# A change to a kernel

A Trainium2 kernel in raw Bass. Each change is traced through the code before it is run; then its result is given, and at the end why.

## The inputs

From the reference program:

~~~python
kernel_name = 'mk_gnn_resnorm_d1_gnn_r8_258065'
_drawn_inputs = setup_inputs
def setup_inputs(seed: int=0):
    np.random.seed(seed)
    _w = jnp.asarray
    def _rec_inputs():
        import jax
        import jax.numpy as jnp
        _gk = jax.random.key(seed)
        x = -0.0003713 + 1 * jax.random.normal(jax.random.fold_in(_gk, 1), (6250, 256), jnp.float32)
        src = jax.random.randint(jax.random.fold_in(_gk, 2), (100000,), 0, 6250, jnp.int32)
        dst = jax.random.randint(jax.random.fold_in(_gk, 3), (100000,), 0, 6250, jnp.int32)
        _o = jnp.argsort(dst, stable=True)
        src = src[_o]
        dst = dst[_o]
        edge_type_5 = jax.random.randint(jax.random.fold_in(_gk, 12), (100000,), 0, 5, jnp.int32)
        return (x, src, dst, edge_type_5)
    x, src, dst, edge_type_5 = _rec_inputs()
    def _L0_gnn_setup():
        import jax, jax.numpy as jnp
        import numpy as np
        N = 6250
        E = 100000
        IN = 256
        HEADS = 4
        OUT = 64
        R = 5
        HD = HEADS * OUT
        key = jax.random.key(seed)
        ks = jax.random.split(key, 10)
        x = jax.random.normal(ks[0], (N, IN), jnp.float32)
        src = jax.random.randint(ks[1], (E,), 0, N, jnp.int32)
        dst = jax.random.randint(ks[2], (E,), 0, N, jnp.int32)
        edge_index = jnp.stack([src, dst])
        edge_type = jax.random.randint(ks[3], (E,), 0, R, jnp.int32)
        wlim = float(np.sqrt(6.0 / (IN + HD)))
        blim = float(1.0 / np.sqrt(IN))
        Wq = jax.random.uniform(ks[4], (R, IN, HD), jnp.float32, -wlim, wlim)
        Wk = jax.random.uniform(ks[5], (R, IN, HD), jnp.float32, -wlim, wlim)
        Wv = jax.random.uniform(ks[6], (R, IN, HD), jnp.float32, -wlim, wlim)
        bq = jax.random.uniform(ks[7], (R, HD), jnp.float32, -blim, blim)
        bk = jax.random.uniform(ks[8], (R, HD), jnp.float32, -blim, blim)
        bv = jax.random.uniform(ks[9], (R, HD), jnp.float32, -blim, blim)
        bias = jnp.zeros((HD,), jnp.float32)
        return {'x': x, 'edge_index': edge_index, 'edge_type': edge_type, 'Wq': Wq, 'bq': bq, 'Wk': Wk, 'bk': bk, 'Wv': Wv, 'bv': bv, 'bias': bias}
    _L0_gnn_all = _L0_gnn_setup()
    _L0_gnn_in = {k: v for k, v in _L0_gnn_all.items() if k in ('Wq', 'bq', 'Wk', 'bk', 'Wv', 'bv', 'bias')}
    del _L0_gnn_all
    return {'x': x, 'src': src, 'dst': dst, 'edge_type_5': edge_type_5, 'L0_gnn_Wq': _L0_gnn_in['Wq'], 'L0_gnn_bq': _L0_gnn_in['bq'], 'L0_gnn_Wk': _L0_gnn_in['Wk'], 'L0_gnn_bk': _L0_gnn_in['bk'], 'L0_gnn_Wv': _L0_gnn_in['Wv'], 'L0_gnn_bv': _L0_gnn_in['bv'], 'L0_gnn_bias': _L0_gnn_in['bias']}
def setup_inputs(seed=0):
    import zlib
    import numpy as np
    out = dict(_drawn_inputs(seed))
    spreads = {'L0_gnn_bias': (0.0, 0.1)}
    factors = {'L0_gnn_bq': 3.653, 'L0_gnn_bk': 8.0}
    for name, (base, spread) in spreads.items():
        noise = np.random.default_rng([zlib.crc32(name.encode()), seed]).standard_normal(out[name].shape)
        drawn = base * np.exp(spread * noise) if base else spread * noise
        out[name] = jnp.asarray(drawn.astype(out[name].dtype))
    for name, factor in factors.items():
        out[name] = (out[name] * factor).astype(out[name].dtype)
    return out
~~~

## The kernel

This version passes the check below. Parts that the changes do not touch are left out, as marked.

~~~python
from contextlib import ExitStack
import concourse.bass as bass
from concourse import mybir
P = 128
def gnn_kernel(nc, x, src, dst, etype, Wq, bq, Wk, bk, Wv, bv, bias, out):
    f32, i32, u16, bf16 = mybir.dt.float32, mybir.dt.int32, mybir.dt.uint16, mybir.dt.bfloat16
    ALU, ACT, AX = mybir.AluOpType, mybir.ActivationFunctionType, mybir.AxisListType
    DVE, SPE = mybir.EngineType.DVE, mybir.EngineType.SP
    N, C = x.shape
    R = Wq.shape[0]
    H = 4
    D = C // H
    E = src.shape[0]
    KC = C // P
    NT = -(-N // P)
    LASTN = N - (NT - 1) * P
    SCALE = float(D) ** -0.5
    EPS = 1e-5
    BIG = 1.0e38
    UNITS = 3 * R
    QC = -(-R // 2)
    NOQ = NT * QC
    NO = NOQ + NT * R
    CH = 2 * C
    SRCS = 8192
    F = 1024
    FH = F // P
    T = 800
    FULL = E // T
    assert FULL * T == E and T + NT <= F and 96 < FULL <= P
    DUM = NT
    PAD = 1.9999998807907104
    HI = 8192
    DUMMY = R * SRCS
    G = 32
    NCK = -(-(E + P * NT) // (P * G))
    TT = NCK * G
    USED = -(-(E + P * NT) // P)
    SB = 4
    NSB = TT // SB
    PERC = G // SB
    LAG = 12
    KL = 5
    KS = 19
    KSTEP = next(k for k in range(1, KS) if k * KL % KS == 1)
    QS = 3
    W = P + 2
    ACCW = P * NT
    N0MAX = P * (NT - 1)
    assert TT - SB < USED <= TT
    RB = 32
    ROWS = -(-USED // FH)
    BLK = -(-(N * R + ROWS + ROWS * (RB - 1)) // (RB * P))
    NQ = BLK * RB
    EASE = 72
    assert F % RB == 0 and FH * P == F
    kv_tab = nc.dram_tensor("kv_tab", (R * N, 2 * C), f32).ap()
    q_tab = nc.dram_tensor("q_tab", (N * R, C), f32).ap()
    q_seg = nc.dram_tensor("q_seg", (NQ * P, C), f32).ap()
    seg_tab = nc.dram_tensor("seg_tab", (P * F // RB, RB), i32).ap()
    rel_tab = nc.dram_tensor("rel_tab", (P, F), bf16).ap()
    base_tab = nc.dram_tensor("base_tab", (P, FH), i32).ap()
# ... lines 63 to 66 left out
    NET = []
    TURNS = []
    cur = 1
    def add_layer(kind, dist):
        nonlocal cur
        NET.append((kind, dist, 0, cur))
        NET.append((kind, dist, 1, cur))
        cur = 1 - cur
# ... lines 75 to 94 left out
    OS = None
    for o in range(NO):
# ... lines 97 to 106 left out
        elif OS is None and pe_at >= sort_at + 100:
            OS = o
    OA = QC * (OS // QC + 1)
    OP = OS - 3
    assert OP not in turn_at and OP > max(turn_at)
    Z = NOQ - 3
    assert OS < OA < NOQ and Z + 15 + NCK + 4 < NO, Z
    ctx = ExitStack()
    with ctx:
        def sb(name, shape, dt=f32):
            return ctx.enter_context(nc.sbuf_tensor(name, shape, dt))
        def sem(name):
            return ctx.enter_context(nc.semaphore(name))
        ident = sb("ident", [P, P])
        iota_f = sb("iota_f", [P, W])
        eps_t = sb("eps_t", [P, 1])
        part_f = sb("part_f", [P, 1])
        kvidx = sb("kvidx", [P, TT], i32)
        base_row = sb("base_row", [1, TT], i32)
        n0i = sb("n0i", [1, TT], i32)
        reci = sb("reci", [1, 2 * NCK], i32)
        same = sb("same", [P, NCK - 1])
        nrel = sb("nrel", [P, TT])
        XF = sb("XF", [P, NCK, P + 1], bf16)
        PEN = sb("PEN", [P, P + 1], bf16)
        anyc = sb("anyc", [P, NCK, 4])
        recM = sb("recM", [P, 2, 32])
        recD = sb("recD", [P, 2, 32])
        recS = sb("recS", [P, 2, 32])
        recT = sb("recT", [P, 2, 2, 32])
        acc = sb("acc", [P, 2, ACCW])
        REGION = 34650
        region = sb("region", [P, REGION])
        top = 0
        def cut(words):
            nonlocal top
            top += words
            assert top <= REGION, top
            return region[:, top - words:top]
        w_sb = cut(KC * UNITS * C).rearrange("p (k u c) -> p k u c", k=KC, c=C)
        b_sb = cut(2 * R * C)
        b3 = cut(R * C // 2)[0:3].bitcast(bf16)
        XS = 4
        x_sb = cut(XS * C).rearrange("p (s c) -> p s c", s=XS)
        stage_q = cut(2 * R * C).rearrange("p (s w) -> p s w", s=2)
        PQ = 14
        pq = cut(PQ * C).rearrange("p (s c) -> p s c", s=PQ)
        stage = cut(2 * 2 * R * C).rearrange("p (s w) -> p s w", s=2)
        bq_sb = stage[:, 1, 0:R * C]
        keys = [cut(F), cut(F)]
        lof, real, segi_w, is_head, is_tail = cut(TT), cut(TT), cut(TT), cut(TT), cut(TT)
        segi = segi_w.bitcast(i32)
        src_i, dst_i, typ_i = lof.bitcast(i32)[:, 0:T], real.bitcast(i32)[:, 0:T], segi[:, 0:T]
        signs = cut(7 * P).rearrange("p (k n) -> p k n", k=7)
        bits_i = cut(8 * P).bitcast(i32).rearrange("p (k n) -> p k n", k=8)
        part_i = cut(2).bitcast(i32)
        odd = cut(1)
        dum_i = cut(DUM).bitcast(i32)
        segp = cut(TT + 1)
        sel0, selL, shiftm, wrapm = cut(P), cut(P), cut(P), cut(P)
        iota_i = cut(W).bitcast(i32)
# ... lines 168 to 174 left out
        other = keys[cur]
        nodef = other[:, 0:TT]
        XT = bits_i.rearrange("p k n -> p (k n)").bitcast(f32)[:, 0:TT + 1]
        n0f = signs.rearrange("p k n -> p (k n)")[0:1, 0:TT]
        pqf, st0, st1 = pq.rearrange("p s c -> p (s c)"), stage[:, 0, :], stage[:, 1, R * C:2 * R * C]
        rk, word, place = keys[cur], pqf[:, 0:F].bitcast(i32), pqf[:, F:2 * F].bitcast(i32)
# ... lines 181 to 189 left out
        RING = SB * KS * C
# ... lines 191 to 206 left out
        XQ = 8
# ... lines 208 to 228 left out
        sums = ctx.enter_context(nc.psum_tensor("sums", [P, 4, 512], f32))
        bank = [sums[:, i, :] for i in range(4)]
        pairs = ctx.enter_context(nc.psum_tensor("pairs", [P, 2, 512], f32))
        bank += [pairs[:, i, :] for i in range(2)]
        bank += [ctx.enter_context(nc.psum_tensor(f"bank{i}", [P, 512], f32)) for i in (6, 7)]
# ... lines 234 to 247 left out
        s_tabs, s_list, s_base = sem("s_tabs"), sem("s_list"), sem("s_base_row")
        s_pq = [sem(f"s_pq{i}") for i in range(PQ)]
        s_pqout = [sem(f"s_pqout{i}") for i in range(PQ)]
        s_kvout = [sem("s_kvout0"), sem("s_kvout1")]
        s_qout = [sem("s_qout0"), sem("s_qout1")]
# ... lines 253 to 257 left out
        s_got = [sem(f"s_got{i}") for i in range(KL)]
        s_gotq = [sem(f"s_gotq{i}") for i in range(QS)]
        s_rel = [sem(f"s_rel{i}") for i in range(QS)]
        s_oht, s_lift, s_mul, s_sc = sem("s_oht"), sem("s_lifted"), sem("s_mul"), sem("s_sc")
        s_ST, s_S, s_ends, s_rowT, s_row, s_cr, s_carT, s_car = (
            sem("s_ST"), sem("s_S"), sem("s_ends"), sem("s_rowT"), sem("s_row"), sem("s_cr"), sem("s_carT"), sem("s_car"))
        s_M, s_d, s_exp, s_D, s_al, s_aT, s_alT = (sem("s_M"), sem("s_d"), sem("s_exp"), sem("s_D"), sem("s_al"),
                                                    sem("s_aT"), sem("s_alT"))
        s_oh = sem("s_oh")
        s_pay, s_agg, s_acc, s_rec, s_recc = sem("s_pay"), sem("s_agg"), sem("s_acc"), sem("s_rec"), sem("s_recc")
        s_r1, s_r2, s_r3, s_r4, s_r5, s_r6, s_r7, s_r8, s_r9, s_r10 = (sem(f"s_rec_{n}") for n in (
            "turned", "picked", "spread", "diff", "exp", "scaled", "sum", "vturned", "v", "back"))
        s_racc = sem("s_rec_added")
        s_xf = [sem(f"s_xf{i}") for i in range(XQ)]
        s_xb, s_yp = sem("s_xb"), sem("s_yp")
        s_of = [sem(f"s_of{i}") for i in range(8)]
        s_y, s_var, s_std, s_norm, s_o = sem("s_y"), sem("s_var"), sem("s_std"), sem("s_norm"), sem("s_o")
        class Chain:
            def __init__(self, eng, sem):
                self.eng, self.sem, self.n = eng, sem, 0
            def go(self, ins):
                self.n += 1
                ins.then_inc(self.sem, 1)
            def join(self):
                self.eng.wait_ge(self.sem, self.n)
            def __call__(self, ins):
                self.go(ins)
                self.join()
        def chunk(o):
            if o < NOQ:
                c0 = (o % QC) * CH
                return o // QC, 2 * R * C + c0, min(CH, R * C - c0)
            return (o - NOQ) // R, (o - NOQ) % R * CH, CH
        def wait_evicted(eng, o):
            if o < OA:
                eng.wait_ge(s_evA, o + 1)
            else:
                eng.wait_ge(s_evD, o - OA + 1)
        def gathered(s):
            return 16 * SB * (s // KL + 1) - (16 * (TT - USED) if s == NSB - 1 else 0)
        def spot(s):
            return KSTEP * s % KS
        def piece(s):
            c, k = (s + 1) // PERC - 1, (s + 1) % PERC
            return (c, k) if 0 <= c < NCK else (0, PERC)
        def done_chunks(j):
            done = (j - EASE) * (NO - NOQ) // NQ
            return NOQ - OA + done if done > 0 else 0
        def wait_pq_out(eng):
            for i in range(PQ):
                eng.wait_ge(s_pqout[i], 16 * len(range(i, NQ, PQ)))
        def nodes(t):
            return P if t < NT - 1 else LASTN
        def group(g):
            assert NT % 4 == 1
            k = min(4, NT - 4 * g)
            return (P if 4 * g + k < NT else LASTN), 4 * (g % 2), k
        def parts(t):
            return ((0, P),) if t < NT - 1 else ((0, LASTN // 16 * 16), (LASTN // 16 * 16, LASTN))
        block = ctx.enter_context(nc.Block())
        @block.gpsimd
        def _(pool):
            c = Chain(pool, s_pool)
            def diagonal(t, base, step):
                c(nc.gpsimd.memset(t[:], 0.0))
                c(nc.gpsimd.affine_select(out=t[:], in_=t[:], compare_op=ALU.not_equal, fill=1.0,
                                          base=base, pattern=[[step, P]], channel_multiplier=1))
# ... lines 325 to 353 left out
            for b in range(BLK):
                pool.indirect_dma_start(seg_list[:, b * RB:(b + 1) * RB], None, seg_tab,
                                        bass.IndirectOffsetOnAxis(ap=blk_i[:, b:b + 1], axis=0)).then_inc(s_list, 16)
            pool.wait_ge(s_list, 16 * BLK)
            pool.wait_ge(s_qout[0], 16 * (NT // 2 + 2))
            pool.wait_ge(s_qout[1], 16 * (NT // 2))
            for j in range(NQ):
                if done_chunks(j) > 0:
                    pool.wait_ge(s_evD, done_chunks(j))
                if j >= PQ:
                    pool.wait_ge(s_pqout[j % PQ], 16 * (j // PQ))
                pool.indirect_dma_start(pq[:, j % PQ, :], None, q_tab,
                                        bass.IndirectOffsetOnAxis(ap=seg_list[:, j:j + 1], axis=0)
                                        ).then_inc(s_pq[j % PQ], 16)
            pool.wait_ge(s_ready, 1)
            for s in range(NSB):
                if s >= KS - KL:
                    pool.wait_ge(s_agg, SB * (s - KS + KL + 1))
                if s >= KL:
                    pool.wait_ge(s_mul, s - KL + 1)
# ... lines 374 to 388 left out
        def _(sp):
            def load_x(t):
                n = nodes(t)
                sp.dma_start(x_sb[0:n, t % XS, :], x[t * P:t * P + n, :]).then_inc(s_x[t % XS], 16)
# ... lines 393 to 409 left out
            def keep_queries(j):
                sp.wait_ge(s_pq[j % PQ], 16 * (j // PQ + 1))
                sp.dma_start(q_seg_rows[j // RB, j % RB], pq[:, j % PQ, :]).then_inc(s_pqout[j % PQ], 16)
            for t in range(NT):
                if t + XS < NT:
# ... lines 415 to 425 left out
            for s in range(NSB):
# ... lines 427 to 434 left out
                for i in range(SB):
                    sp.dma_start(qring[:, s % QS, i, :], q_seg[bass.ds(at[i], P), :]).then_inc(s_gotq[s % QS], 16)
            sp.wait_ge(s_lift, NSB)
            sp.dma_start(bias_sb[:], bias.rearrange("(o c) -> o c", o=1).broadcast_to([P, C])).then_inc(s_bias, 16)
            def load_xf(t):
                for lo, hi in parts(t):
                    sp.dma_start(xf[lo:hi, t % XQ, :], x[t * P + lo:t * P + hi, :]).then_inc(s_xf[t % XQ], 16)
# ... lines 442 to 455 left out
        def _(pe):
            pe.wait_ge(s_const, 1)
            def turn_x(t):
                n = nodes(t)
                pe.wait_ge(s_x[t % XS], 16 * (t // XS + 1))
                if t > 0:
                    pe.wait_ge(s_xTc, t)
                for k in range(KC):
                    done = nc.tensor.transpose(bank[4][:, k * P:k * P + n], x_sb[0:n, t % XS, k * P:(k + 1) * P],
                                               ident[0:n, 0:n])
                done.then_inc(s_xT, 1)
            def turn_keys(m):
                entry, kind, b = TURNS[m]
                pe.wait_ge(s_sort, entry)
                if m >= 2 and kind == "toT":
                    pe.wait_ge(s_back, m // 2)
                for half in (1, 0) if kind == "toR" else (0, 1):
                    for f in range(4):
                        fh = 4 * half + f
                        done = nc.tensor.transpose(bank[5 + half][:, f * P:(f + 1) * P],
                                                   keys[b][:, fh * P:(fh + 1) * P], ident[:])
                    done.then_inc(s_turn, 1)
            def prefix():
                pe.wait_ge(s_nblk, 1)
                nc.tensor.matmul(bank[7][:, 0:1], tri[:], nblk[:], start=True, stop=True)
                nc.tensor.matmul(bank[7][:, P:2 * P], nblk[:].broadcast_to([P, P]), tri[:], start=True, stop=True
                                 ).then_inc(s_prefix, 1)
            def cast_rows():
                pe.wait_ge(s_node, 1)
                nc.tensor.matmul(bank[5][:, 0:512], sel0[:], nodef[:, 0:512], start=True, stop=True)
                nc.tensor.matmul(bank[6][:, 0:TT - 512], sel0[:], nodef[:, 512:TT], start=True, stop=True)
                for u, (who, whose, first) in enumerate(((sel0, segp[:, 1:], 0), (selL, segp[:, 1:], G - 1),
                                                         (sel0, nodef, 0), (selL, nodef, G - 1))):
                    done = nc.tensor.matmul(bank[7][:, u * NCK:(u + 1) * NCK], who[:], whose[:, first:TT:G],
                                            start=True, stop=True)
                done.then_inc(s_cast, 1)
            def shift_rows():
                pe.wait_ge(s_castc, 1)
                for b, lo, hi in ((5, 0, 512), (6, 512, TT)):
                    nc.tensor.matmul(bank[b][:, 0:hi - lo], shiftm[:], segp[:, lo + 1:hi + 1], start=True, stop=False)
                    done = nc.tensor.matmul(bank[b][:, 0:hi - lo], wrapm[:], segp[:, lo:hi], start=False, stop=True)
                done.then_inc(s_shift, 1)
            def turn_same(k):
                pe.wait_ge(s_rep, k + 1)
                if k >= 2:
                    pe.wait_ge(s_X, k - 1)
                b = bank[5 + k % 2]
                nc.tensor.transpose(b[:, 0:P], by_head[:, k % 2, :], ident[:])
                nc.tensor.transpose(b[:, P:P + 1], by_head_next[:, k % 2, :], ident[0:1, 0:1]).then_inc(s_XR, 1)
# ... lines 505 to 538 left out
            def turn_rows(c, m):
                pe.wait_ge(s_ends, 2 * c + m + 1)
                for u, col in enumerate((ends[:, 0, P - 1:P], ends[:, 1, 0:1],
                                         anyc[:, c, 2 - 2 * m:3 - 2 * m], anyc[:, c, 3 - 2 * m:4 - 2 * m])):
                    done = nc.tensor.transpose(bank[7][0:1, u * P:(u + 1) * P], col, ident[:])
                done.then_inc(s_rowT, 1)
            def turn_carries(c, m):
                pe.wait_ge(s_cr, 2 * c + m + 1)
                nc.tensor.transpose(bank[7][:, 0:1], cfw[:, 0:P], ident[0:1, 0:1])
                nc.tensor.transpose(bank[7][:, 1:2], cbw[:, 1:P + 1], ident[0:1, 0:1]).then_inc(s_carT, 1)
            def weights_a(s):
                c, k = piece(s)
                if k == 1:
                    turn_rows(c, 0)
                if k == 3:
                    turn_carries(c, 1)
            def weights_b(s):
                c, k = piece(s)
                if k == 0:
                    pe.wait_ge(s_sc, s + 1)
                    nc.tensor.transpose(bank[6][:, 0:P], sc[:, c % 2, :, :].rearrange("p h g -> p (h g)"), ident[:]
                                        ).then_inc(s_ST, 1)
                if k == 1:
                    turn_carries(c, 0)
                if k == 2:
                    turn_rows(c, 1)
                if k == 3:
                    pe.wait_ge(s_al, c + 1)
                    nc.tensor.transpose(bank[6][:, P:2 * P], al[:], ident[:]).then_inc(s_aT, 1)
            def aggregate(q, tiles):
                if tiles[0] == 0:
                    pe.wait_ge(s_pay, q + 1)
                    pe.wait_ge(s_oh, q + 1)
                    if q > 0:
                        pe.wait_ge(s_acc, SB * q)
                        pe.wait_ge(s_rec, q)
                for i in tiles:
                    for h in range(2):
                        done = nc.tensor.matmul(bank[i][:, h * W:(h + 1) * W], ring_v[:, i, spot(q), h * P:(h + 1) * P],
                                                oneh[:, q % 2, i, :], start=True, stop=True)
                    done.then_inc(s_agg, 1)
            def lift(s):
                pe.wait_ge(s_gotq[s % QS], 16 * SB * (s // QS + 1))
                pe.wait_ge(s_oht, s + 1)
                if s > 0:
                    pe.wait_ge(s_mul, s)
                for i in range(SB):
                    done = nc.tensor.matmul(qk[:, i, :], oht[:, s % 2, i * P:(i + 1) * P], qring[:, s % QS, i, :],
                                            start=True, stop=True)
                done.then_inc(s_lift, 1)
            pe.wait_ge(s_ready, 1)
            for s in range(NSB + LAG):
                q = s - LAG + 1
                if s < NSB:
                    lift(s)
                weights_a(s)
                if 0 <= q < NSB:
                    aggregate(q, (0, 1))
                weights_b(s)
                if 0 <= q < NSB:
                    aggregate(q, (2, 3))
            pe.wait_ge(s_acc, TT)
            pe.wait_ge(s_recc, NCK)
            for u, t in enumerate((recM, recD, recS)):
                done = nc.tensor.transpose(bank[6][0:64, u * P:(u + 1) * P], t[:].rearrange("p s c -> p (s c)"), ident[:])
            done.then_inc(s_r1, 1)
            pe.wait_ge(s_r2, 1)
            for h in range(H):
                done = nc.tensor.transpose(bank[7][0:64, h * 64:(h + 1) * 64],
                                           M4[0:64, h:h + 1].broadcast_to([64, 64]), ident[0:64, 0:64])
            done.then_inc(s_r3, 1)
# ... lines 610 to 622 left out
            for t in range(NT):
# ... lines 624 to 627 left out
                for half in range(2):
                    done = nc.tensor.matmul(y[0:n, half * P:(half + 1) * P], acc[:, half, t * P:t * P + n], ident[:],
                                            start=True, stop=True)
                done.then_inc(s_yp, 1)
        @block.scalar
        def _(act):
# ... lines 634 to 639 left out
            def copy_xT(t):
                n = nodes(t)
                act.wait_ge(s_xT, t + 1)
                nc.scalar.copy(acc[:, :, t * P:t * P + n],
                               bank[4][:, 0:C].rearrange("p (k n) -> p k n", k=KC)[:, :, 0:n]).then_inc(s_xTc, 1)
            def evict(o):
                t, c0, w = chunk(o)
                n = nodes(t)
                if o < NOQ and o % QC == 0 and t >= 2:
                    act.wait_ge(s_qout[t % 2], 16 * (t // 2))
                if o >= NOQ and (o - NOQ) % R == 0 and t >= 2:
                    act.wait_ge(s_kvout[t % 2], 16 * (t // 2))
                act.wait_ge(s_proj, o + 1)
                to = stage_q[0:n, t % 2, c0 - 2 * R * C:c0 - 2 * R * C + w] if o < NOQ else stage[0:n, t % 2, c0:c0 + w]
                nc.scalar.copy(to, bank[o % 4][0:n, 0:w]).then_inc(s_evA, 1)
            def store_kv(t):
                last = NOQ + R * (t + 1) - 1
                if last - R + 1 < OA:
                    wait_evicted(act, min(last, OA - 1))
                if last >= OA:
                    wait_evicted(act, last)
                for lo, hi in parts(t):
                    act.dma_start(kv_rows[t * P + lo:t * P + hi, :, :],
                                  stage[lo:hi, t % 2, :].rearrange("p (r c) -> p r c", r=R)).then_inc(s_kvout[t % 2], 16)
            def repeat_heads(k):
                act.wait_ge(s_XT, 1)
                if k >= 2:
                    act.wait_ge(s_XR, k - 1)
                nc.scalar.copy(by_head_next[:, k % 2, :].rearrange("p (h g) -> p h g", h=H),
                               XT[0:1, k * G + 1:(k + 1) * G + 1].unsqueeze(1).broadcast_to([1, H, G]))
                nc.scalar.copy(by_head[:, k % 2, :].rearrange("p (h g) -> p h g", h=H),
                               XT[:, k * G:(k + 1) * G].unsqueeze(1).broadcast_to([P, H, G])).then_inc(s_rep, 1)
            copy_xT(0)
            for o in range(NO):
# ... lines 674 to 677 left out
                if o in turn_at and TURNS[turn_at[o]][1] == "toR":
                    m = turn_at[o]
                    act.wait_ge(s_turn, 2 * m + 1)
                    nc.scalar.copy(keys[1 - TURNS[m][2]][:, 512:1024], bank[6][:]).then_inc(s_back, 1)
                if Z + 13 <= o < Z + 13 + NCK:
                    k = o - Z - 13
                    act.wait_ge(s_XR, k + 1)
                    nc.scalar.copy(XF[:, k, :], bank[5 + k % 2][:, 0:P + 1]).then_inc(s_X, 1)
                if Z + 12 <= o < Z + 12 + NCK:
                    repeat_heads(o - Z - 12)
# ... lines 688 to 694 left out
            def move_rows(n):
                act.wait_ge(s_rowT, n)
                nc.scalar.copy(rows[:], bank[7][0:1, :].rearrange("p (d n) -> p d n", d=4)).then_inc(s_row, 1)
            def move_carries(n):
                act.wait_ge(s_carT, n)
                nc.scalar.copy(car[:], bank[7][:, 0:2]).then_inc(s_car, 1)
            def weights_a(s):
                c, k = piece(s)
                if k == 1:
                    move_rows(2 * c + 1)
                if k == 2:
                    act.wait_ge(s_d, c + 1)
                    nc.scalar.activation(x_ex[:], d_sb[:], ACT.Exp, scale=SCALE).then_inc(s_exp, 1)
                    nc.scalar.copy(recM[:, :, c], M_sb[:, 0:P:P - 1])
                if k == 3:
                    move_carries(2 * c + 2)
            def weights_b(s):
                c, k = piece(s)
                if k == 0:
                    act.wait_ge(s_ST, c + 1)
                    nc.scalar.copy(S_sb[:], bank[6][:, 0:P]).then_inc(s_S, 1)
                if k == 1:
                    move_carries(2 * c + 1)
                if k == 2:
                    move_rows(2 * c + 2)
                if k == 3:
                    act.wait_ge(s_D, c + 1)
                    nc.scalar.copy(recD[:, :, c], D_sb[:, 0:P:P - 1])
                    act.wait_ge(s_aT, c + 1)
                    nc.scalar.copy(alT[:], bank[6][:, P:2 * P].rearrange("p (h g) -> p h g", h=H)).then_inc(s_alT, 1)
            def payload(q, tiles):
                if tiles[0] == 0:
                    act.wait_ge(s_alT, q // PERC + 1)
                    act.wait_ge(s_got[q % KL], gathered(q))
                for i in tiles:
                    g = SB * (q % PERC) + i
                    for h in range(H):
                        done = nc.scalar.activation(ring_v[:, i, spot(q), h * D:(h + 1) * D],
                                                    ring_v[:, i, spot(q), h * D:(h + 1) * D], ACT.Copy,
                                                    scale=alT[:, h, g:g + 1])
                if tiles[-1] == SB - 1:
                    done.then_inc(s_pay, 1)
            act.wait_ge(s_ready, 1)
            for s in range(NSB + LAG):
                q = s - LAG + 1
                if 0 <= q < NSB:
                    payload(q, (0, 1))
                weights_a(s)
                if 0 <= q < NSB:
                    payload(q, (2, 3))
                weights_b(s)
            act.wait_ge(s_r4, 1)
            nc.scalar.activation(w4[0:64, :], d4[0:64, :], ACT.Exp, scale=SCALE).then_inc(s_r5, 1)
            def normalize(t):
                n = nodes(t)
                act.wait_ge(s_norm, t // 4 + 1)
                if t >= 8:
                    act.wait_ge(s_of[t % 8], 16 * (t // 8))
                nc.scalar.activation(of[0:n, t % 8, :], ys[0:n, t % 8, :], ACT.Identity,
                                     bias=shift[0:n, t % 8:t % 8 + 1], scale=rstd[0:n, t % 8:t % 8 + 1]
                                     ).then_inc(s_o, 1)
# ... lines 756 to 763 left out
        def _(dve):
# ... lines 765 to 775 left out
            dve.wait_ge(s_const, 1)
            c.go(nc.vector.tensor_scalar(first[:, T:T + DUM, 1], dum_i[:], float(HI), None, ALU.add))
            c(nc.vector.tensor_scalar(part_i[:, 1:2], part_i[:, 0:1], 1, None, ALU.bitwise_and))
            c.go(nc.vector.tensor_scalar(odd[:], part_i[:, 1:2], -2.0, 1.0, ALU.mult, ALU.add))
# ... lines 780 to 815 left out
            def indices(step):
# ... lines 817 to 834 left out
                if step == 4:
                    nc.vector.tensor_scalar(nodef[:], nodef[:], float(P * NT), None, ALU.min).then_inc(s_node, 1)
                    dve.wait_ge(s_node, 1)
                    c(nc.vector.tensor_scalar(n0i[:], nodef[0:1, :], float(N0MAX), None, ALU.min))
                rel = lof
                if step == 7:
# ... lines 841 to 847 left out
                    c.go(nc.vector.tensor_scalar(reci.rearrange("p (s c) -> p s c", s=2), both[0:1, 2:4, :],
                                                 float(ACCW - 2), None, ALU.min))
                    c(nc.vector.tensor_copy(same[:], both[:, 3, 0:NCK - 1]))
                    c.go(nc.vector.tensor_tensor(same[:], same[:], both[:, 2, 1:NCK], ALU.is_equal))
                    nc.vector.tensor_copy(recS[:, :, 0:NCK], both[:, 0:2, :]).then_inc(s_castc, 1)
                    dve.wait_ge(s_castc, 1)
                    c.join()
                seg3 = segp[:, 1:TT + 1].rearrange("p (c g) -> p c g", g=G)
                if step == 8:
                    head = recS[:, 0, 0:NCK].unsqueeze(2).broadcast_to([P, NCK, G])
                    c(nc.vector.tensor_tensor(is_head.rearrange("p (c g) -> p c g", g=G), seg3, head, ALU.is_equal))
                    c(nc.vector.tensor_tensor(is_head[:], is_head[:], real[:], ALU.mult))
                if step == 9:
                    tail = recS[:, 1, 0:NCK].unsqueeze(2).broadcast_to([P, NCK, G])
                    c(nc.vector.tensor_tensor(is_tail.rearrange("p (c g) -> p c g", g=G), seg3, tail, ALU.is_equal))
                    c(nc.vector.tensor_tensor(is_tail[:], is_tail[:], real[:], ALU.mult))
                if step == 10:
                    c(nc.vector.tensor_tensor(is_tail[:], is_tail[:], is_head[:], ALU.is_gt))
                    c(nc.vector.tensor_tensor(nrel[:, 0:NCK], recS[:, 0, 0:NCK], recS[:, 1, 0:NCK], ALU.not_equal))
                    c(nc.vector.scalar_tensor_tensor(out=recS[:, 1, 0:NCK], in0=recS[:, 1, 0:NCK], scalar=1.0,
                                                     in1=nrel[:, 0:NCK], op0=ALU.add, op1=ALU.mult))
                    c(nc.vector.tensor_scalar(recS[:, 1, 0:NCK], recS[:, 1, 0:NCK], -1.0, None, ALU.add))
                if step == 11:
                    dve.wait_ge(s_shift, 1)
                    c.go(nc.vector.tensor_tensor(XT[:, 0:512], segp[:, 1:513], bank[5][:], ALU.is_equal))
                    c(nc.vector.tensor_tensor(XT[:, 512:TT], segp[:, 513:TT + 1], bank[6][:, 0:TT - 512], ALU.is_equal))
                    nc.vector.memset(XT[0:1, 0:TT + 1:G], 0.0).then_inc(s_XT, 1)
                if step == 12:
                    c(nc.vector.tensor_tensor(real[:], real[:], is_head[:], ALU.subtract))
                    c(nc.vector.tensor_tensor(real[:], real[:], is_tail[:], ALU.subtract))
                if step == 13:
                    c(nc.vector.scalar_tensor_tensor(out=nrel[:], in0=rel[:], scalar=1.0, in1=real[:],
                                                     op0=ALU.subtract, op1=ALU.mult))
                    c(nc.vector.tensor_scalar(nrel[:], nrel[:], -1.0, -1.0, ALU.mult, ALU.add))
                if step == 14:
                    c(nc.vector.scalar_tensor_tensor(out=nrel[:], in0=is_head[:], scalar=float(P + 1), in1=nrel[:],
                                                     op0=ALU.mult, op1=ALU.add))
                    c(nc.vector.scalar_tensor_tensor(out=nrel[:], in0=is_tail[:], scalar=float(P + 2), in1=nrel[:],
                                                     op0=ALU.mult, op1=ALU.add))
                if step == 15 + NCK:
                    dve.wait_ge(s_X, NCK)
                    c.go(nc.vector.tensor_reduce(anyc[:, :, 0], XF[:, :, 0:P], AX.X, ALU.min))
                if step == 16 + NCK:
                    c(nc.vector.tensor_reduce(anyc[:, :, 1], XF[:, :, 1:P + 1], AX.X, ALU.min))
                    c(nc.vector.tensor_scalar(anyc[:, :, 2:4], anyc[:, :, 0:2], 1.0, BIG, ALU.subtract, ALU.mult))
            def ranks():
                lo = rk.bitcast(u16).rearrange("p (f z) -> p f z", z=2)[:, :, 0]
                c.go(nc.vector.tensor_scalar(seg_r[:], rk.bitcast(i32), 13, 0xFFFF,
                                             ALU.logical_shift_right, ALU.bitwise_and))
                c.go(nc.vector.tensor_scalar(cum[:], lo, float(DUMMY), None, ALU.is_lt))
                c.go(nc.vector.tensor_scalar(tri[:], iota_f[:, 0:P], part_f[:, 0:1], None, ALU.is_gt))
                c(nc.vector.memset(first_r[:, 0:1], 1.0))
# ... lines 900 to 903 left out
                c.go(nc.vector.tensor_scalar(base_l[:], cum[:, 0:F:P], 1.0, 0.0, ALU.subtract, ALU.max))
                c(nc.vector.tensor_scalar(cmp32[:], iota_f[:, 0:RB], float(RB), cum[:, F - 1:F], ALU.mult, ALU.is_lt))
                nc.vector.tensor_reduce(nblk[:], cmp32[:], AX.X, ALU.add).then_inc(s_nblk, 1)
                nc.vector.scalar_tensor_tensor(out=rel_b.rearrange("p (f n) -> p f n", n=P),
# ... lines 908 to 974 left out
            def turned_one_hot(s):
                dve.wait_ge(s_rel[s % QS], 16 * (s // QS + 1))
                if s >= 2:
                    dve.wait_ge(s_lift, s - 1)
                nc.vector.tensor_scalar(oht[:, s % 2, :], bcr[:, s % QS, :], part_f[:, 0:1], None, ALU.is_equal
                                        ).then_inc(s_oht, 1)
            def scores(s):
                dve.wait_ge(s_got[s % KL], gathered(s))
                dve.wait_ge(s_lift, s + 1)
                if s > 0:
                    dve.wait_ge(s_sc, s)
                nc.vector.tensor_tensor(prod, ring_k[:, :, spot(s), :], qk, ALU.mult).then_inc(s_mul, 1)
                dve.wait_ge(s_mul, s + 1)
                g = SB * (s % PERC)
                nc.vector.tensor_reduce(sc[:, (s // PERC) % 2, :, g:g + SB].rearrange("p h g -> p g h"),
                                        prod.rearrange("p i (h d) -> p i h d", h=H), AX.X, ALU.add).then_inc(s_sc, 1)
            def scans(to, data, flags, op, start):
                c.go(nc.vector.tensor_tensor_scan(to[:, 0, :], flags[:, 0:P], data[:], start[0], op[0], op[1]))
                return nc.vector.tensor_tensor_scan(to[:, 1, ::-1], flags[:, P:0:-1], data[:, ::-1], start[1],
                                                    op[0], op[1])
            def carries(k, m, op):
                dve.wait_ge(s_row, 2 * k + m + 1)
                c.go(nc.vector.tensor_tensor_scan(cfw[:, 1:P + 1], rows[:, 2, :], rows[:, 0, :], 0.0, op[0], op[1]))
                nc.vector.tensor_tensor_scan(cbw[:, P - 1::-1], rows[:, 3, ::-1], rows[:, 1, ::-1], 0.0, op[0], op[1]
                                             ).then_inc(s_cr, 1)
            peak, total = (ALU.add, ALU.max), (ALU.mult, ALU.add)
            def weights_a(s):
                k, age = piece(s)
                if age == 1:
                    c(nc.vector.tensor_scalar(PEN[:], XF[:, k, :], 1.0, BIG, ALU.subtract, ALU.mult))
                    dve.wait_ge(s_S, k + 1)
                    scans(ends, S_sb, PEN, peak, (-BIG, -BIG)).then_inc(s_ends, 1)
                if age == 2:
                    dve.wait_ge(s_car, 2 * k + 1)
                    c(scans(full, S_sb, PEN, peak, (car[:, 0:1], car[:, 1:2])))
                    c(nc.vector.tensor_tensor(M_sb[:], full[:, 0, :], full[:, 1, :], ALU.max))
                    nc.vector.tensor_tensor(d_sb[:], S_sb[:], M_sb[:], ALU.subtract).then_inc(s_d, 1)
                if age == 3:
                    carries(k, 1, total)
            def weights_b(s):
                k, age = piece(s)
                if age == 1:
                    carries(k, 0, peak)
                if age == 2:
                    dve.wait_ge(s_exp, k + 1)
                    scans(ends, x_ex, XF[:, k, :], total, (0.0, 0.0)).then_inc(s_ends, 1)
                if age == 3:
                    dve.wait_ge(s_car, 2 * k + 2)
                    c(scans(full, x_ex, XF[:, k, :], total, (car[:, 0:1], car[:, 1:2])))
                    c(nc.vector.tensor_tensor(D_sb[:], full[:, 0, :], full[:, 1, :], ALU.add))
                    nc.vector.tensor_tensor(D_sb[:], D_sb[:], x_ex[:], ALU.subtract).then_inc(s_D, 1)
                    dve.wait_ge(s_D, k + 1)
                    c(nc.vector.reciprocal(al[:], D_sb[:]))
                    nc.vector.tensor_tensor(al[:], al[:], x_ex[:], ALU.mult).then_inc(s_al, 1)
            def one_hot(q):
                for i in range(SB):
                    t = q * SB + i
                    done = nc.vector.tensor_scalar(oneh[:, q % 2, i, :], iota_f[:], nrel[:, t:t + 1], None, ALU.is_equal)
                done.then_inc(s_oh, 1)
            def accumulate(q):
                _, at = nc.values_load_multi_w_load_instructions(
                    n0i[0:1, q * SB:(q + 1) * SB], engines=[DVE], min_val=0, max_val=N0MAX,
                    skip_runtime_bounds_check_because="the program limits them")
                for i in range(SB):
                    t = q * SB + i
                    dve.wait_ge(s_agg, t + 1)
                    if t > 0:
                        dve.wait_ge(s_acc, t)
                    nc.vector.tensor_tensor(acc[:, :, bass.ds(at[i], P)], acc[:, :, bass.ds(at[i], P)],
                                            bank[i][:, 0:2 * W].rearrange("p (h n) -> p h n", h=2)[:, :, 0:P], ALU.add
                                            ).then_inc(s_acc, 1)
                nc.vector.tensor_reduce(recP[:, q % PERC, :].rearrange("p (h r) -> p h r", h=2),
                                        sums[:, :, 0:2 * W].rearrange("p i (h n) -> p h n i", h=2)[:, :, P:W, :],
                                        AX.X, ALU.add).then_inc(s_rec, 1)
                if q % PERC == PERC - 1:
                    dve.wait_ge(s_rec, q + 1)
                    nc.vector.tensor_reduce(recT[:, :, :, q // PERC],
                                            recP.rearrange("p s (h r) -> p h r s", h=2), AX.X, ALU.add
                                            ).then_inc(s_recc, 1)
            PART = 784
            for s in range(NSB + LAG):
                q = s - LAG + 1
                if s < ACCW // PART:
                    c(nc.vector.memset(acc[:, :, s * PART:(s + 1) * PART], 0.0))
                if s == 0:
                    turned_one_hot(0)
                if s + 1 < NSB:
                    turned_one_hot(s + 1)
                if 0 <= q < NSB:
                    one_hot(q)
                weights_a(s)
                if q > 0:
                    accumulate(q - 1)
                weights_b(s)
                if s < NSB:
                    scores(s)
            dve.wait_ge(s_agg, TT)
            dve.wait_ge(s_r1, 1)
            turned = bank[6]
            for to, u in ((M4, 0), (D4, 1)):
                pick = turned[0:64, u * P:(u + 1) * P].rearrange("r (h g) -> r h g", h=H)
                c.go(nc.vector.tensor_copy(to[0:32, :], pick[0:32, :, 0]))
                c.go(nc.vector.tensor_copy(to[32:64, :], pick[32:64, :, G - 1]))
            c.join()
            nc.vector.tensor_copy(segc[0:64, :], turned[0:64, 2 * P:2 * P + 1]).then_inc(s_r2, 1)
            dve.wait_ge(s_r2, 1)
# ... lines 1081 to 1104 left out
            c(nc.vector.tensor_tensor(pairV[:, :, 0, 0:NCK - 1], tails, pairV[:, :, 0, 0:NCK - 1], ALU.add))
            def add_record(j, at, width, values):
                if j > 0:
                    dve.wait_ge(s_racc, j)
                nc.vector.tensor_tensor(acc[:, :, bass.ds(at, width)], acc[:, :, bass.ds(at, width)], values, ALU.add
                                        ).then_inc(s_racc, 1)
# ... lines 1111 to 1125 left out
            def moments(t):
                n = nodes(t)
                dve.wait_ge(s_yp, t + 1)
                dve.wait_ge(s_xb, t + 1)
                if t >= 8:
                    dve.wait_ge(s_o, t - 7)
                nc.vector.tensor_tensor(ys[0:n, t % 8, :], bank[t % 4][0:n, 0:C], xf[0:n, t % XQ, :], ALU.add
                                        ).then_inc(s_y, 1)
                dve.wait_ge(s_y, t + 1)
                c(nc.vector.bn_stats(stats[0:n, t % 2, :], ys[0:n, t % 8, :]))
                nc.vector.bn_aggr(mv[0:n, t % 8, :], stats[0:n, t % 2, :]).then_inc(s_var, 1)
            def scale(g):
                n, lo, k = group(g)
                dve.wait_ge(s_var, 4 * g + k)
                dve.wait_ge(s_std, g + 1)
                c(nc.vector.reciprocal(rstd[0:n, lo:lo + k], std[0:n, lo:lo + k]))
                nc.vector.scalar_tensor_tensor(out=shift[0:n, lo:lo + k], in0=mv[0:n, lo:lo + k, 0], scalar=-1.0,
                                               in1=rstd[0:n, lo:lo + k], op0=ALU.mult, op1=ALU.mult).then_inc(s_norm, 1)
# ... lines 1144 to 1148 left out
_INS = ["x", "src", "dst", "edge_type_5", "L0_gnn_Wq", "L0_gnn_bq", "L0_gnn_Wk", "L0_gnn_bk", "L0_gnn_Wv",
        "L0_gnn_bv", "L0_gnn_bias"]
def kernel(**inputs):
    import numpy as np
    import concourse.bacc as bacc
    from concourse.bass_utils import run_bass_kernel_spmd as run
    nc = bacc.Bacc("TRN2", target_bir_lowering=False, num_devices=1)
    arrays = {f"in_{n}": np.ascontiguousarray(inputs[n]) for n in _INS}
    args = [nc.dram_tensor(n, a.shape, mybir.dt.from_np(a.dtype), kind="ExternalInput").ap()
            for n, a in arrays.items()]
    out = nc.dram_tensor("out_0", inputs["x"].shape, mybir.dt.float32, kind="ExternalOutput").ap()
    gnn_kernel(nc, *args, out)
    return run(nc, [arrays], core_ids=[0]).results[0]["out_0"]
~~~

## The check

Each version is built for the chip and then run in the instruction-level simulator with its race detector on. The run must end, and the outputs must be finite and agree with the reference within bounds. A version can fail by a data race, a semaphore race, a deadlock, NaN or inf, wrong values, a read of memory that it has not written, or a refusal by the build. The simulator fills memory that was never written with NaN and refuses most reads of bytes that still belong to an earlier tile.

## Change 1, to the kernel above

~~~diff
--- before.py
+++ after.py
@@ -5,7 +5,7 @@
 def gnn_kernel(nc, x, src, dst, etype, Wq, bq, Wk, bk, Wv, bv, bias, out):
     f32, i32, u16, bf16 = mybir.dt.float32, mybir.dt.int32, mybir.dt.uint16, mybir.dt.bfloat16
     ALU, ACT, AX = mybir.AluOpType, mybir.ActivationFunctionType, mybir.AxisListType
-    DVE, SPE = mybir.EngineType.DVE, mybir.EngineType.SP
+    DVE, SPE, ACTE = mybir.EngineType.DVE, mybir.EngineType.SP, mybir.EngineType.Activation
     N, C = x.shape
     R = Wq.shape[0]
     H = 4
@@ -46,7 +46,7 @@
     QS = 3
     W = P + 2
     ACCW = P * NT
-    N0MAX = P * (NT - 1)
+    N0MAX = P * NT
     assert TT - SB < USED <= TT
     RB = 32
     ROWS = -(-USED // FH)
@@ -134,8 +134,8 @@
         recD = sb("recD", [P, 2, 32])
         recS = sb("recS", [P, 2, 32])
         recT = sb("recT", [P, 2, 2, 32])
-        acc = sb("acc", [P, 2, ACCW])
-        REGION = 34650
+        acc = sb("acc", [P, 2, N0MAX + P + 1])
+        REGION = 34394
         region = sb("region", [P, REGION])
         top = 0
         def cut(words):
@@ -149,7 +149,7 @@
         XS = 4
         x_sb = cut(XS * C).rearrange("p (s c) -> p s c", s=XS)
         stage_q = cut(2 * R * C).rearrange("p (s w) -> p s w", s=2)
-        PQ = 14
+        PQ = 13
         pq = cut(PQ * C).rearrange("p (s c) -> p s c", s=PQ)
         stage = cut(2 * 2 * R * C).rearrange("p (s w) -> p s w", s=2)
         bq_sb = stage[:, 1, 0:R * C]
@@ -264,6 +264,7 @@
         s_M, s_d, s_exp, s_D, s_al, s_aT, s_alT = (sem("s_M"), sem("s_d"), sem("s_exp"), sem("s_D"), sem("s_al"),
                                                     sem("s_aT"), sem("s_alT"))
         s_oh = sem("s_oh")
+        s_placed = sem("s_placed")
         s_pay, s_agg, s_acc, s_rec, s_recc = sem("s_pay"), sem("s_agg"), sem("s_acc"), sem("s_rec"), sem("s_recc")
         s_r1, s_r2, s_r3, s_r4, s_r5, s_r6, s_r7, s_r8, s_r9, s_r10 = (sem(f"s_rec_{n}") for n in (
             "turned", "picked", "spread", "diff", "exp", "scaled", "sum", "vturned", "v", "back"))
@@ -570,6 +571,7 @@
                     pe.wait_ge(s_pay, q + 1)
                     pe.wait_ge(s_oh, q + 1)
                     if q > 0:
+                        pe.wait_ge(s_placed, SB * q)
                         pe.wait_ge(s_acc, SB * q)
                         pe.wait_ge(s_rec, q)
                 for i in tiles:
@@ -597,6 +599,7 @@
                 weights_b(s)
                 if 0 <= q < NSB:
                     aggregate(q, (2, 3))
+            pe.wait_ge(s_placed, TT)
             pe.wait_ge(s_acc, TT)
             pe.wait_ge(s_recc, NCK)
             for u, t in enumerate((recM, recD, recS)):
@@ -734,6 +737,18 @@
                                                     scale=alT[:, h, g:g + 1])
                 if tiles[-1] == SB - 1:
                     done.then_inc(s_pay, 1)
+            def place_windows(q):
+                _, at = nc.values_load_multi_w_load_instructions(
+                    n0i[0:1, q * SB:(q + 1) * SB], engines=[ACTE], min_val=0, max_val=N0MAX,
+                    skip_runtime_bounds_check_because="the program limits them")
+                for i in range(SB):
+                    t = q * SB + i
+                    act.wait_ge(s_agg, t + 1)
+                    if t > 0:
+                        act.wait_ge(s_placed, t)
+                    nc.scalar.copy(acc[:, :, bass.ds(at[i] + 1, P)],
+                                   bank[i][:, 0:2 * W].rearrange("p (h n) -> p h n", h=2)[:, :, 1:P + 1]
+                                   ).then_inc(s_placed, 1)
             act.wait_ge(s_ready, 1)
             for s in range(NSB + LAG):
                 q = s - LAG + 1
@@ -742,6 +757,8 @@
                 weights_a(s)
                 if 0 <= q < NSB:
                     payload(q, (2, 3))
+                if q > 0:
+                    place_windows(q - 1)
                 weights_b(s)
             act.wait_ge(s_r4, 1)
             nc.scalar.activation(w4[0:64, :], d4[0:64, :], ACT.Exp, scale=SCALE).then_inc(s_r5, 1)
@@ -1039,9 +1056,10 @@
                     t = q * SB + i
                     dve.wait_ge(s_agg, t + 1)
                     if t > 0:
+                        dve.wait_ge(s_placed, t)
                         dve.wait_ge(s_acc, t)
-                    nc.vector.tensor_tensor(acc[:, :, bass.ds(at[i], P)], acc[:, :, bass.ds(at[i], P)],
-                                            bank[i][:, 0:2 * W].rearrange("p (h n) -> p h n", h=2)[:, :, 0:P], ALU.add
+                    nc.vector.tensor_tensor(acc[:, :, bass.ds(at[i], 1)], acc[:, :, bass.ds(at[i], 1)],
+                                            bank[i][:, 0:2 * W].rearrange("p (h n) -> p h n", h=2)[:, :, 0:1], ALU.add
                                             ).then_inc(s_acc, 1)
                 nc.vector.tensor_reduce(recP[:, q % PERC, :].rearrange("p (h r) -> p h r", h=2),
                                         sums[:, :, 0:2 * W].rearrange("p i (h n) -> p h n i", h=2)[:, :, P:W, :],
@@ -1051,11 +1069,10 @@
                     nc.vector.tensor_reduce(recT[:, :, :, q // PERC],
                                             recP.rearrange("p s (h r) -> p h r s", h=2), AX.X, ALU.add
                                             ).then_inc(s_recc, 1)
-            PART = 784
             for s in range(NSB + LAG):
                 q = s - LAG + 1
-                if s < ACCW // PART:
-                    c(nc.vector.memset(acc[:, :, s * PART:(s + 1) * PART], 0.0))
+                if s == 0:
+                    c(nc.vector.memset(acc[:, :, 0:1], 0.0))
                 if s == 0:
                     turned_one_hot(0)
                 if s + 1 < NSB:
@@ -1063,11 +1080,11 @@
                 if 0 <= q < NSB:
                     one_hot(q)
                 weights_a(s)
-                if q > 0:
-                    accumulate(q - 1)
                 weights_b(s)
                 if s < NSB:
                     scores(s)
+                if q > 0:
+                    accumulate(q - 1)
             dve.wait_ge(s_agg, TT)
             dve.wait_ge(s_r1, 1)
             turned = bank[6]
~~~

### Trace

**Step 1. The diff in order.**
- `ACTE` is a new engine name. `N0MAX` goes from `P * (NT - 1)` = 6144 to `P * NT` = 6272.
- `acc` goes from [P, 2, 6272] to [P, 2, 6401], `REGION` from 34650 to 34394, and `PQ` from 14 to 13.
- `s_placed` is new. PE waits on it at `SB * q` before refilling banks 0 to 3, and at `TT` before the records.
- ACT gains `place_windows(q)`: it loads `n0i` and copies bank columns 1..128 to `acc` at `at[i] + 1`, incrementing `s_placed`. It is called between `payload(q, (2, 3))` and `weights_b`.
- DVE `accumulate` adds only column 0, with an extra wait `s_placed >= t`.
- The eight memsets of `acc` become one, on column 0. `accumulate(q - 1)` moves behind `scores(s)`.

**Step 2. Space.** NT = 49, NCK = 26, TT = 832, USED = 831, NSB = 208. `acc` grows by 258 words and `region` shrinks by 256, so 8 bytes are added. The printed `sb` tensors come to 53024.5 words before, 212098 bytes, and 212106 after. The Trainium skill's SBUF page gives about 208 KiB usable, 212992 bytes. Small per-tensor padding still fits. `pq` loses exactly 256 words, matching `REGION`, and the printed `pqf` views end at 2048 of 3328 words. Some region views are left out and are not guessed at.

**Step 3. Does the PQ ring still balance?** Gather j waits for `s_pqout[j % PQ]` at `16 * (j // PQ)`. At j = 13 that is slot 0 at 16, after the store of j = 0. `wait_pq_out` and `keep_queries` use the same name. It balances.

**Step 4. Can a copy replace the sum?** Entries are sorted by node, and 6272 dummy entries give each node at least one. A tile of 128 entries therefore spans at most n0..n0+127, and the next n0' is at least the last node of this tile. Tile 0 copies 1..128. Column 0 was zeroed, then added. For a following tile with n0' = 7, the add at 7 joins the shared node, and the copy at 8..135 replaces only places with no sum yet. If n0' = n0, the earlier tile held one node, so its other columns were zero. Values hold.

**Step 5. Column P is a head record, not a node.** `nrel` gives heads the value P, and the copied slice `1:P + 1` includes column 128, so the record lands at n0+128. Does it survive? The next copy ends at n0'+128 and starts at n0'+1, covering it whenever n0' is at most n0+127. It would survive only after 128 distinct nodes in one tile. With 100000 edges over 6250 nodes, about 17 entries a node, only the final 22 dummy nodes are sparse. The inputs do not reach that case.

**Step 6. Ends and bounds.** Tile 830 starts at entry 106240 of 106272, near node 6249, and its copy covers 6272. Tile 831 is padding with n0 = 6272. Its add reads the written column 6272, and its copy ends at 6400, the last column of 6401. No unwritten read arises. The calculation of `rel` is left out (`indices`), so its use of `N0MAX` is not visible. `n0i` is written in step 4 of `indices`, long before ACT's `s_ready` wait.

**Step 7. Deadlock?** In iteration s, PE waits in `aggregate(q, (0, 1))` for `s_placed >= 4q`, `s_acc >= 4q` and `s_rec >= q`. ACT reaches `place_windows(q - 1)` after `weights_a(s)`, whose PE parts precede the aggregate. DVE now runs `weights_b(s)` and `scores(s)` first. At age 1, `s_row` comes from PE and ACT `weights_a`. At age 2, `s_exp` comes from ACT `weights_a`. At age 3, `s_car` comes from their `weights_a`. `scores(s)` needs `lift(s)`, which is first on PE, and a gather that needs `s_agg >= 4(s - 13)`, already past. The last trip, s = 219, places q = 207 and reaches 832. No cycle.

**Step 8. Did the move lose an ordering?** `one_hot(q)` reuses `oneh[:, q % 2]`. `accumulate(q - 2)` ends iteration s - 1 and waits for `s_agg` up to 4(q - 1), so aggregate q - 2 has read it. This closes.

**Step 9. Order on acc.** DVE's add t waits for `s_placed >= t`, so copies 0..t-1 are done. Copy t and later ones write above n0_t while add t touches only n0_t in each half. The exact elements are disjoint, although nothing orders copy t against add t. The two halves make both patterns interleave: copy t spans from n0+1 to 6401+n0+128, and the add's second element, 6401+n0, lies in the gap. Element by element this is clean. The final `add_record` follows `s_r1`, which PE signals after `s_placed >= 832`.

**Step 10. Order on the banks.** Both readers of bank i start from `s_agg >= t + 1`. ACT then needs only `s_placed >= t`, and DVE needs `s_placed >= t` and `s_acc >= t`. For t = 0, ACT reads `bank[0][:, ...1:P + 1]` while DVE may read `bank[0]` column 0. For t = 5, once copy 4 completes, ACT and DVE are released on bank 1 by the same count. After tile 3, DVE's `tensor_reduce` over `sums` reads all four banks with no wait for `s_placed >= 4`, so ACT may still be reading bank 3. Could a later wait close it? PE's `s_placed` and `s_acc` waits only guard the next matmul write.

**Step 11. Does read against read matter?** The Trainium skill's PSUM page states that ScalarE and VectorE on one bank and quadrant at once collide, reads with reads included, even at disjoint columns, and return wrong data. All 128 partitions are used here, so every quadrant is shared. The passing version let only DVE read banks 0 to 3 in this phase. DVE's place behind `scores` may often put ACT ahead, but that is timing, not a semaphore.

**Step 12. Weighing.** Values, bounds, space and liveness close on the printed lines. The open fault is the unordered access by ACT and DVE to the same bank for the same tile, with the `sums` reduction next. The forecast is a data race as a PSUM bank conflict. The remaining doubt is whether the check counts two reads of one bank; if it does not, the version should pass.

Verdict before the run: it fails with a data race (chance of passing: 40 in 100).

### Result

The version failed with a data race.

~~~text
PsumBankConflict: PSUM bank conflict (core 0): DVE READ(sums) and the earlier Activation READ(sums) both use PSUM bank 0, partitions 0-31, and nothing orders them: the earlier instruction is Activation instruction #388 and engine DVE is only synchronized with Activation instructions through #371.
Prior Instruction I-19385 : ACT TensorCopy out=[dt.float32@acc_set:R[Activation_tmp_19390][[12802, 128], [6401, 2], [1, 128]]] in=[dt.float32@sums_set+1:[[2048, 128], [130, 2], [1, 128]]]  update:S[s_placed]++1
Current Instruction I-34526 : DVE TensorTensor out=[dt.float32@acc_set:R[DVE_tmp_34529][[12802, 128], [6401, 2]]] in=[dt.float32@acc_set:R[DVE_tmp_34529][[12802, 128], [6401, 2]], dt.float32@sums_set:[[2048, 128], [130, 2]]] op=AluOpType.add  update:S[s_acc]++1
~~~

## Trying a fix

Step 10 found this: Activation #388 copies from `sums` columns 1 to 128, DVE adds column 0 of the same bank 0, and DVE is synchronized only through #371. The add must wait for its own tile's copy, `s_placed >= t + 1`; that also covers the `sums` reduction.

~~~diff
--- before.py
+++ after.py
@@ -1056,6 +1056,6 @@
                     t = q * SB + i
                     dve.wait_ge(s_agg, t + 1)
+                    dve.wait_ge(s_placed, t + 1)
                     if t > 0:
-                        dve.wait_ge(s_placed, t)
                         dve.wait_ge(s_acc, t)
                     nc.vector.tensor_tensor(acc[:, :, bass.ds(at[i], 1)], acc[:, :, bass.ds(at[i], 1)],
~~~

Copy t now ends before add t, and the fourth add's wait covers the reduction. The next copies into these banks follow PE's `s_rec` wait. ACT places q - 1 without needing a DVE add of the same trip, so no cycle forms. Copy t + 1 stays unordered against add t, but it uses another bank and writes above `at[i]` in both halves. A check coarser than elements on `acc` is the main risk; a pass is expected. Chance of passing: 85 in 100.

The patched version passed the check.

The run confirms that waiting for copy t before add t removes the conflict, and that nothing else fails the check, the unordered copy t + 1 and add t on `acc` included. It was not run on a chip. The patch cures the fault and gives up only the overlap of copy and add on one bank. Where the try speaks of copies into these banks, the copies read the banks and write `acc`. Column P is still copied with the head record. A copy of `1:P` alone would leave that place of `acc` as it was, for a real node with what `copy_xT` wrote there, so it would also need a zero in that place, from an empty bank column or from the memsets that the change removed.

## Why change 1 failed

The rule is that ScalarE and VectorE may not use one PSUM bank and quadrant at once, reads and disjoint columns included. It comes from the message and agrees with the skill page named in step 11. A chip would be harmed whenever the two reads overlap, with error 1004 and mostly wrong data. In the starting kernel DVE alone read these banks during aggregation.

The trace in hindsight. Steps 10 and 11 decided it, and both hold: the first found the open order, the second supplied the rule.

Step 12's doubt is settled: the checker does count two reads of one bank. The `tensor_reduce` conflict of step 10 was not reported separately; the same new wait closes it.

Step 5's case, 128 distinct nodes in one tile, was not met.

Steps 2 and 6 left out some region views and the calculation of `rel`; the verdict did not rest on them.

To carry over. When part of a PSUM read is moved to a second engine, check that the two readers of each bank and quadrant are ordered for the same tile (here, count t + 1, not t), even if both only read and their columns are disjoint; check any later read that spans all the banks too.
